# A change to a kernel

A Trainium2 kernel in Tile for eight cores. Each change is traced through the code before it is run; then its result is given, and at the end why.

## The inputs

From the reference program:

~~~python
kernel_name = 'mk_conv_seq_d2_conv_nchw512_101b3e'
~~~

The reference program's inputs, by name, type and shape, before any split over the cores:

~~~text
x: bfloat16 [8, 512, 32, 32]
L0_conv_gn_w: bfloat16 [512]
L0_conv_gn_b: bfloat16 [512]
L0_conv_qkv_w: bfloat16 [1536, 512]
L0_conv_qkv_b: bfloat16 [1536]
L0_conv_proj_w: bfloat16 [512, 512]
L0_conv_proj_b: bfloat16 [512]
L1_conv_wq: bfloat16 [512, 512]
L1_conv_wk: bfloat16 [512, 512]
L1_conv_wv: bfloat16 [512, 512]
L1_conv_wo: bfloat16 [512, 512]
L1_conv_ln_w: bfloat16 [512]
L1_conv_ln_b: bfloat16 [512]
~~~

## The kernel

This version passes the check below. Parts that the changes do not touch are left out, as marked.

~~~python
import numpy as np
from concourse import mybir, bass
from concourse.masks import make_identity
from concourse.libnrt import PhysicalAddress, get_dma_mask_from_physical, logical_to_physical_core_id
from concourse.kernels.custom_comms.operand import DstId, remote_transfer
BF = mybir.dt.bfloat16
F32 = mybir.dt.float32
FH = mybir.dt.float16
I32 = mybir.dt.int32
U8 = mybir.dt.uint8
AF = mybir.ActivationFunctionType
ALU = mybir.AluOpType
ET = mybir.EngineType
AX = mybir.AxisListType
PSUM = bass.MemoryType.PSUM
EPS = 1e-5
NPB = 8
def input_shard_spec():
    return {"x": (("core_a", "core_b", "hbm"), None, None, None)}
GROUPS = [(0, 0), (0, 1), (1, 0), (1, 1), (2, 0), (3, 0), (2, 1), (3, 1)]
def attention_order(tasks, amin=3, slack=2):
    S_COST, AV_COST, EXP, SW = 0.264, 0.264, 0.906, 0.109
# ... lines 23 to 84 left out
def kernel(tc, ins, outs):
# ... lines 86 to 93 left out
    rconst = np.tile(128.0 * (7 - np.arange(8)), (128, 1)).astype(np.float32)
    tabs = np.concatenate([gmat, trin, rconst, np.tile(np.arange(256), (128, 1))], axis=1).astype(np.float32)
    tabs_d = nc.inline_tensor(tabs, name="tabs_tab")
    from contextlib import ExitStack
    with ExitStack() as es:
        cp = es.enter_context(tc.tile_pool(name="const", bufs=1))
        ident = cp.tile([128, 128], BF, name="ident")
        identh = cp.tile([128, 128], FH, name="identh")
        identf = cp.tile([128, 128], F32, name="identf")
        onesf = cp.tile([128, 128], F32, name="onesf")
        onesb = cp.tile([128, 1], BF, name="onesb")
        nones = cp.tile([128, 1], BF, name="nones")
        tabs_t = cp.tile([128, 520], F32, name="tabs_t")
        G, trin_t, rconst_t, iotaf = tabs_t[:, 0:128], tabs_t[:, 128:256], tabs_t[:, 256:264], tabs_t[:, 264:520]
        iota = cp.tile([128, 256], BF, name="iota")
        epsc = cp.tile([128, 2], F32, name="epsc")
        dum = cp.tile([128, 2], F32, name="dum")
        vrows = cp.tile([32, 128], BF, name="vrows")
        vec = cp.tile([128, 24], F32, name="vec")
        bvr = cp.tile([128, 512], BF, name="bvr")
        pbr = cp.tile([128, 512], BF, name="pbr")
        lnb_b = cp.tile([128, 4, 128], BF, name="lnb_b")
        wprojT = cp.tile([128, 4, 512], BF, name="wprojT")
        wqT = cp.tile([128, 4, 512], BF, name="wqT")
        wkT = cp.tile([128, 4, 512], BF, name="wkT")
        wqc = cp.tile([128, 4, 512], FH, name="wqc")
        wkc = cp.tile([128, 4, 512], FH, name="wkc")
        wmean = cp.tile([128, 8], F32, name="wmean")
        woT = cp.tile([128, 4, 512], BF, name="woT")
        wvn = cp.tile([128, 4, 512], BF, name="wvn")
        wovT = cp.tile([128, 4, 512], BF, name="wovT")
        xTb = cp.tile([128, 8, 512], F32, name="xTb")
        attT = cp.tile([128, 4, 1024], FH, name="attT")
        x1Tb = cp.tile([128, 8, 512], BF, name="x1Tb")
        x1b = cp.tile([128, 4, 1024], BF, name="x1b")
        imp = cp.tile([128, 8], F32, name="imp")
        impc = cp.tile([128, 8], F32, name="impc")
        impm = cp.tile([128, 8], I32, name="impm")
        junk = cp.tile([128, 512], BF, name="junk")
        junka = cp.tile([128, 512], BF, name="junka")
        jd = cp.tile([128, 8, 128], BF, name="jd")
        impm8 = cp.tile([128, 1], U8, name="impm8")
        dcol = cp.tile([128, 1], F32, name="dcol")
        imprs = cp.tile([128, 512], F32, name="imprs")
        ownb = cp.tile([128, 8], F32, name="ownb")
        nlw = cp.tile([128, 4], F32, name="nlw")
        nb16 = cp.tile([128, 4], BF, name="nb16")
        onesm = cp.tile([128, 128], BF, name="onesm")
        bsq = cp.tile([128, 4], F32, name="bsq")
        D = [cp.tile([128, max(t, 1) * 128], BF, name=f"D{t}") for t in range(8)]
        own = cp.tile([128, 8], F32, name="own")
        dia = cp.tile([128, 8], F32, name="dia")
        lall = cp.tile([128, 64], F32, name="lall")
        dgp = es.enter_context(tc.tile_pool(name="dgp", bufs=8))
        col = lambda k, t: vec[:, k * 4 + t:k * 4 + t + 1]
        ap_es = ExitStack()
        ap = ap_es.enter_context(tc.tile_pool(name="attn", bufs=1))
        pp = ap_es.enter_context(tc.tile_pool(name="pbuf", bufs=NPB))
        atp = ap_es.enter_context(tc.tile_pool(name="attb", bufs=2))
        x_sb = ap.tile([128, 4, 1024], BF, name="x_sb")
        xT = ap.tile([128, 8, 512], BF, name="xT")
        h_sb = ap.tile([128, 4, 1024], FH, name="h_sb")
        wqkvT = ap.tile([128, 4, 1536], BF, name="wqkvT")
        QT = ap.tile([128, 4, 1024], FH, name="QT")
        KT = ap.tile([128, 4, 1024], FH, name="KT")
        vaug = ap.tile([128, 8, 8, 65], FH, name="vaug")
        stat = ap.tile([128, 3, 4], F32, name="stat")
        gsq = ap.tile([128, 4], F32, name="gsq")
        bs = ap.tile([128, 4, 2, 6], F32, name="bs")
        gv = ap.tile([128, 4], F32, name="gv")
        ga = ap.tile([128, 4], F32, name="ga")
        gb = ap.tile([128, 4], F32, name="gb")
        junk0 = ap.tile([128, 1024], BF, name="junk0")
# ... lines 167 to 189 left out
        for dst, src in ((wprojT, proj_w), (wkT, wk), (wqT, wq), (woT, wo)):
# ... lines 191 to 206 left out
        with ExitStack() as pes:
            sps = pes.enter_context(tc.tile_pool(name="s_ps", bufs=2, space=PSUM))
            aps = pes.enter_context(tc.tile_pool(name="a_ps", bufs=1, space=PSUM))
            fps = pes.enter_context(tc.tile_pool(name="f_ps", bufs=2, space=PSUM))
            fill = lambda: fps.tile([128, 512], F32, tag="f", name="fill")
            filb = lambda: fps.tile([128, 512], BF, tag="f", name="fillb")
            with tc.manual_schedule(engines={ET.PE, ET.Activation, ET.DVE}):
# ... lines 214 to 247 left out
                nc.scalar.activation(dum[:, 1:2], dum[:, 0:1], AF.Exp)
            def qk_task(kind, p, hf):
                ps = fill()
                base = 0 if kind == "q" else 512
                for k in range(4):
                    nc.tensor.matmul(ps[:], lhsT=wqkvT[:, k, base + p * 128:base + (p + 1) * 128],
                                     rhs=h_sb[:, k, hf * 512:(hf + 1) * 512], start=(k == 0), stop=(k == 3))
                if kind == "q" and p == 0 and hf == 0:
                    nc.scalar.activation(QT[:, p, 0:512], ps[:], AF.Identity, bias=col(2, p))
                elif kind == "q":
                    nc.vector.tensor_scalar(out=QT[:, p, hf * 512:(hf + 1) * 512], in0=ps[:], scalar1=col(2, p), scalar2=None, op0=ALU.add)
                else:
                    nc.vector.tensor_copy(out=KT[:, p, hf * 512:(hf + 1) * 512], in_=ps[:])
            def v_task(p, g):
                ps = fill()
                for j in range(4):
                    jt = 4 * g + j
                    for k in range(4):
                        nc.tensor.matmul(ps[:, j * 128:(j + 1) * 128], lhsT=h_sb[:, k, jt * 128:(jt + 1) * 128],
                                         rhs=wqkvT[:, k, 1024 + p * 128:1024 + (p + 1) * 128], start=(k == 0), stop=(k == 3))
                for j in range(4):
                    nc.vector.tensor_tensor(out=vaug[:, 4 * g + j, 2 * p:2 * p + 2, 0:64],
                                            in0=ps[:, j * 128:(j + 1) * 128].rearrange("p (a d) -> p a d", a=2),
                                            in1=bvr[:, p * 128:(p + 1) * 128].rearrange("p (a d) -> p a d", a=2), op=ALU.add)
            pts, accs, atts = {}, {}, {}
            def s_task(u):
                (p, hf), jt = GROUPS[u // 8], u % 8
                s = sps.tile([128, 2, 512], F32, tag="s", name="s")
                for a in range(2):
                    nc.tensor.matmul(s[:, a, :], lhsT=KT[64 * a:64 * a + 64, p, jt * 128:(jt + 1) * 128],
                                     rhs=QT[64 * a:64 * a + 64, p, hf * 512:(hf + 1) * 512], start=True, stop=True)
                pt = pp.tile([128, 2, 512], FH, tag="pt", name="pt")
                nc.scalar.activation(pt[:], s[:], AF.Exp, scale=0.125)
                pts[u] = pt
            def a_task(u):
                (p, hf), jt = GROUPS[u // 8], u % 8
                if jt == 0:
                    accs[u // 8] = [aps.tile([128, 4, 128], F32, tag=f"acc{a}", name=f"acc{a}") for a in range(2)]
                acc, pt = accs[u // 8], pts[u]
                for a in range(2):
                    for it in range(4):
                        nc.tensor.matmul(acc[a][:, it, 0:65], lhsT=pt[:, a, it * 128:(it + 1) * 128],
                                         rhs=vaug[:, jt, 2 * p + a, :], start=(jt == 0 and it == 0), stop=(jt == 7 and it == 3))
                if jt == 7:
                    att = atp.tile([128, 4, 2, 64], FH, tag="att", name="att")
# ... lines 293 to 295 left out
                    rl = atp.tile([128, 8], F32, tag="rl", name="rl")
                    nc.vector.reciprocal(out=rl[:], in_=lall[:, g8:g8 + 8])
                    for a in range(2):
                        nc.vector.tensor_tensor(out=att[:, :, a, :], in0=acc[a][:, :, 0:64],
                                                in1=rl[:, a * 4:a * 4 + 4].unsqueeze(2).to_broadcast([128, 4, 64]), op=ALU.mult)
                    atts[u // 8] = att
                    if u // 8 < 7:
                        attT_dma(u // 8)
            def attT_dma(g):
                p, hf = GROUPS[g]
                nc.sync.dma_start(out=attT[:, p, hf * 512:(hf + 1) * 512].rearrange("c (t i) -> c t i", t=4),
                                  in_=atts[g][:].rearrange("p t a d -> p (t a d)"), transpose=True)
            def attT_task(g):
                p, hf = GROUPS[g]
                ps = fps.tile([128, 512], FH, tag="f", name="fillh")
                for it in range(4):
                    nc.tensor.transpose(ps[:, it * 128:(it + 1) * 128], atts[g][:, it, :, :].rearrange("p a d -> p (a d)"), identh[:])
                for lo, hi in ((0, 128), (128, 512)):
                    nc.vector.tensor_copy(out=attT[:, p, hf * 512 + lo:hf * 512 + hi], in_=ps[:, lo:hi])
            def wcen_task(i, k):
                w, wc, m = ((wkT, wkc), (wqT, wqc))[i] + (wmean[:, 4 * i + k:4 * i + k + 1],)
                nc.vector.tensor_reduce(out=m, in_=w[:, k, :], axis=AX.X, op=ALU.add)
                nc.vector.tensor_scalar(out=m, in0=m, scalar1=1.0 / 512, scalar2=None, op0=ALU.mult)
                nc.vector.tensor_scalar(out=wc[:, k, :], in0=w[:, k, :], scalar1=m, scalar2=None, op0=ALU.subtract)
            pps = {}
            def proj_mm(t):
                pps[t] = fill()[:]
                for k in range(4):
                    nc.tensor.matmul(pps[t], lhsT=attT[:, k, t * 128:(t + 1) * 128], rhs=wprojT[:, k, :], start=(k == 0), stop=(k == 3))
            def proj_add(t):
                nc.vector.tensor_tensor(out=xTb[:, t, :], in0=pps[t], in1=xTb[:, t, :], op=ALU.add)
                nc.gpsimd.tensor_copy(out=x1Tb[:, t, :], in_=xTb[:, t, :])
                nc.sync.dma_start(out=x1b[:, :, t * 128:(t + 1) * 128], in_=x1Tb[:, t, :], transpose=True)
            def imp_sq(t):
                if t < 4:
                    nc.vector.scalar_tensor_tensor(out=junk[:], in0=xTb[:, t, :], scalar=1.0, in1=xTb[:, t, :], op0=ALU.mult, op1=ALU.mult,
                                                   accum_out=imp[:, t:t + 1])
                else:
                    nc.scalar.activation(junka[:], xTb[:, t, :], AF.Square, accum_out=imp[:, t:t + 1])
            def imp_guard(t):
                if t == 7:
                    nc.vector.tensor_scalar(out=impm8[:], in0=imp[:, t:t + 1], scalar1=3.4e38, scalar2=None, op0=ALU.is_le)
                    nc.vector.copy_predicated(impc[:, t:t + 1], impm8[:], imp[:, t:t + 1])
                else:
                    nc.gpsimd.tensor_scalar(out=impm[:, t:t + 1], in0=imp[:, t:t + 1], scalar1=3.4e38, scalar2=None, op0=ALU.is_le)
                    nc.gpsimd.tensor_tensor(out=impc[:, t:t + 1].bitcast(I32), in0=impm[:, t:t + 1], in1=imp[:, t:t + 1].bitcast(I32), op=ALU.mult)
            dgs = {}
            def imp_dg(t):
                dgs[t] = dgp.tile([128, 128], F32, tag="dg", name="dg")
                if t < 4:
                    nc.vector.tensor_scalar(out=dgs[t][:], in0=identf[:], scalar1=impc[:, t:t + 1], scalar2=None, op0=ALU.mult)
                else:
                    nc.scalar.activation(dgs[t][:], identf[:], AF.Copy, scale=impc[:, t:t + 1])
            def imp_row(t, ps):
                nc.tensor.matmul(ps[:, t % 4 * 128:(t % 4 + 1) * 128], lhsT=onesf[:], rhs=dgs[t][:], start=True, stop=True)
            def cmp_own(t, src, lo, hi, acc):
                nc.vector.tensor_scalar(out=D[t][:, lo:hi], in0=src, scalar1=impc[:, t:t + 1], scalar2=0.0,
                                        op0=ALU.is_ge, op1=ALU.add, accum_out=acc[:, t:t + 1])
            def cmp_dia(t, src):
                nc.vector.scalar_tensor_tensor(out=jd[:, t, :], in0=src, scalar=impc[:, t:t + 1],
                                               in1=trin_t, op0=ALU.subtract, op1=ALU.is_gt, accum_out=dia[:, t:t + 1])
            def row_task():
                ps = fill()
                for t in range(4):
                    imp_row(t, ps)
                nc.vector.tensor_copy(out=imprs[:], in_=ps[:])
            tasks, fns = [], {}
            first = {g: 8 * i for i, g in enumerate(GROUPS)}
            def add(name, fn, deadline=1000, after=None, dep=None, lat=0.0, ev=0.9, soft=1000):
                tasks.append(dict(name=name, cost=1.05, deadline=deadline, after=after, dep=dep, lat=lat, ev=ev, soft=soft))
                fns[name] = fn
            def add_qk(kind, p, hf, dl):
                add((kind, p, hf), lambda: qk_task(kind, p, hf), dl)
            def add_v(p, g, dl):
                add(("v", p, g), lambda: v_task(p, g), dl, ev=1.0)
            for p in range(4):
                f0, f1 = first[p, 0], first[p, 1]
# ... lines 373 to 378 left out
            for t in range(4):
                add(("proj", t), (lambda t: lambda: proj_mm(t))(t), after=5, lat=2.6, ev=0.7, soft=48)
            add(("row", 0), lambda: row_task(), dep=("proj", 3), lat=2.6, ev=0.7, soft=48)
            tasks.sort(key=lambda k: k["deadline"])
            order = attention_order(tasks)
            with tc.manual_schedule(engines={ET.PE, ET.Activation, ET.DVE}):
                aux = []
                for kind, arg in order:
                    if kind == "S":
                        s_task(arg)
                        if aux:
                            aux.pop(0)()
                    elif kind == "A":
                        a_task(arg)
                        if arg >= 24 and arg % 2 == 0 and arg < 40:
                            wcen_task((arg - 24) // 8, (arg - 24) // 2 % 4)
                        if arg == 40:
                            for k in range(4):
                                nc.vector.tensor_scalar(out=lnb_b[:, k, :], in0=onesf[:], scalar1=col(5, k), scalar2=-512.0 ** -0.5,
                                                        op0=ALU.mult, op1=ALU.mult)
                            nc.vector.tensor_scalar(out=nlw[:], in0=vec[:, 16:20], scalar1=-1.0, scalar2=None, op0=ALU.mult)
                            nc.vector.tensor_copy(out=nb16[:], in_=vec[:, 20:24])
                            nc.vector.scalar_tensor_tensor(out=bsq[:], in0=vec[:, 20:24], scalar=-512.0 ** -0.5, in1=vec[:, 20:24],
                                                           op0=ALU.mult, op1=ALU.mult)
                            ps = fill()
                            for k in range(4):
                                nc.tensor.matmul(ps[:, 0:1], lhsT=onesf[:], rhs=bsq[:, k:k + 1], start=(k == 0), stop=(k == 3))
                            nc.vector.tensor_copy(out=dcol[:], in_=ps[:, 0:1])
                    else:
                        if arg[0] == "row":
                            while aux:
                                aux.pop(0)()
                        fns[arg]()
                        if arg[0] == "proj":
                            t = arg[1]
                            proj_add(t)
                            imp_sq(t)
                            imp_guard(t)
                            if t:
                                imp_dg(t - 1)
                            if t == 3:
                                aux.append(lambda: imp_dg(3))
                        elif arg[0] == "row":
                            for t in range(4):
                                aux.append(lambda t=t: (cmp_dia(t, imprs[:, t * 128:(t + 1) * 128]),
                                                        cmp_own(t, imprs[:, 0:t * 128], 0, t * 128, own) if t else None))
                for t in range(4, 8):
                    if t % 2 == 0:
                        sp2 = sps.tile([128, 2, 512], F32, tag="s", name="s")
                    pps[t] = sp2[:, t % 2, :]
                def proj_part(t, lo, hi):
                    for k in range(lo, hi):
                        nc.tensor.matmul(pps[t], lhsT=attT[:, k, t * 128:(t + 1) * 128], rhs=wprojT[:, k, :], start=(k == 0), stop=(k == 3))
                proj_part(4, 0, 3)
                proj_part(5, 0, 3)
                attT_task(7)
                while aux:
                    aux.pop(0)()
                proj_part(6, 0, 3)
                for t in (4, 5, 6):
                    proj_part(t, 3, 4)
                    proj_add(t)
                proj_part(7, 0, 4)
        ap_es.close()
        lp = es.enter_context(tc.tile_pool(name="l1", bufs=1, reuse_waits="tile"))
        yb = lp.tile([128, 4, 1024], BF, name="yb")
        big = [lp.tile([128, 7, 512], BF, name=f"big{c}") for c in range(8)]
        xsel = lp.tile([128, 4, 256], BF, name="xsel")
        S = lp.tile([128, 8, 256], BF, name="S")
        ST = lp.tile([128, 2, 1024], BF, name="ST")
        rank = lp.tile([128, 8], F32, name="rank")
        k2T = lp.tile([128, 4, 256], BF, name="k2T")
        ksq = lp.tile([128, 4, 256], BF, name="ksq")
        q2T = lp.tile([128, 4, 256], BF, name="q2T")
        qsq = lp.tile([128, 4, 256], BF, name="qsq")
        vo = lp.tile([128, 2, 512], BF, name="vo")
        rkr = lp.tile([128, 256], F32, name="rkr")
        rq = lp.tile([128, 2], F32, name="rq")
        rk = lp.tile([128, 2], F32, name="rk")
        cst = lp.tile([128, 2], F32, name="cst")
        Cr = lp.tile([128, 256], F32, name="Cr")
        sc = lp.tile([128, 2, 256], F32, name="sc")
        smn = lp.tile([128, 2], F32, name="smn")
        rsum = lp.tile([128, 2], F32, name="rsum")
        rrs = lp.tile([128, 2], F32, name="rrs")
        P = lp.tile([128, 2, 256], BF, name="P")
        PT = lp.tile([128, 2, 256], BF, name="PT")
        delta = lp.tile([128, 2, 512], BF, name="delta")
        with ExitStack() as pes:
            wp = pes.enter_context(tc.tile_pool(name="w_ps", bufs=4, space=PSUM, reuse_waits="tile"))
            chp = pes.enter_context(tc.tile_pool(name="ch_ps", bufs=3, space=PSUM, reuse_waits="tile"))
            rp = pes.enter_context(tc.tile_pool(name="r_ps", bufs=1, space=PSUM, reuse_waits="tile"))
            work = lambda: wp.tile([128, 512], F32, tag="w", name="work")
            workt = lambda n, dt: wp.tile([128, n], dt, tag="w", name="workt")
            rps = rp.tile([128, 512], F32, name="rps")
            def rank_mm(t, lo, hi):
                for a in range(lo, hi):
                    nc.tensor.matmul(rps[:, a:a + 1], lhsT=D[t][:, a * 128:(a + 1) * 128], rhs=nones[:],
                                     start=(t == 1 and a == 0), stop=(t == 7 and a == 6))
            wps_ = {}
            def wov_mm(k):
                ps = wps_[k] = work()
                for m in range(4):
                    nc.tensor.matmul(ps[:], lhsT=wvn[:, m, k * 128:(k + 1) * 128], rhs=woT[:, m, :], start=(m == 0), stop=(m == 3))
            def wov_ev(k):
                nc.scalar.copy(out=wovT[:, k, :], in_=wps_[k][:])
            chunks = [(ot, hf) for hf in range(2) for ot in range(4)]
            chps = {}
            def chunk_wov(c, lo=0, hi=4):
                ot, hf = chunks[c]
                if lo == 0:
                    chps[c] = chp.tile([128, 512], F32, tag="ch", name="ch")
                ps = chps[c]
                for k in range(lo, hi):
                    nc.tensor.matmul(ps[:], lhsT=wovT[:, k, ot * 128:(ot + 1) * 128], rhs=x1b[:, k, hf * 512:(hf + 1) * 512],
                                     start=(k == 0), stop=False)
                if hi == 4:
                    nc.tensor.matmul(ps[:], lhsT=ident[:], rhs=x1b[:, ot, hf * 512:(hf + 1) * 512], start=False, stop=False)
            def chunk_fin(c):
                ot, hf = chunks[c]
                ps = chps[c]
                for s in range(2):
                    nc.tensor.matmul(ps[:], lhsT=delta[:, s, ot * 128:(ot + 1) * 128], rhs=ST[:, s, hf * 512:(hf + 1) * 512],
                                     start=False, stop=(s == 1))
                if c == 0:
                    nc.scalar.copy(out=yb[:, ot, 0:256], in_=ps[:, 0:256])
                    nc.vector.tensor_copy(out=yb[:, ot, 256:512], in_=ps[:, 256:512])
                else:
                    (nc.scalar.copy if c % 2 == 0 else nc.vector.tensor_copy)(out=yb[:, ot, hf * 512:(hf + 1) * 512], in_=ps[:])
            with tc.manual_schedule(engines={ET.PE, ET.Activation, ET.DVE, ET.Pool}):
                for t in (4, 5):
                    imp_sq(t)
                    imp_guard(t)
                imp_dg(4)
                imp_sq(6)
                imp_guard(6)
                imp_dg(5)
                cmp4 = lambda t: nc.vector.tensor_scalar(out=D[t][:, 0:512], in0=imprs[:], scalar1=impc[:, t:t + 1], scalar2=None, op0=ALU.is_ge)
                cnt = lambda t: nc.scalar.activation(junka[:], D[t][:, 0:512], AF.Copy, accum_out=own[:, t:t + 1])
                proj_add(7)
                imp_sq(7)
                imp_dg(6)
                r1 = work()
                imp_row(4, r1)
                imp_row(5, r1)
                wov_mm(0)
# ... lines 525 to 552 left out
                cmp_dia(6, r1[:, 256:384])
                nc.vector.tensor_tensor(out=own[:, 0:7], in0=rps[:, 0:7], in1=own[:, 0:7], op=ALU.add)
                cmp_dia(7, r1[:, 384:512])
                nc.vector.tensor_tensor(out=rank[:], in0=own[:], in1=dia[:], op=ALU.add)
                nc.scalar.activation(dum[:, 1:2], dum[:, 0:1], AF.Sqrt)
                wov_mm(3)
                wov_ev(3)
                gps_ = [work() for _ in range(2)]
                for t in range(8):
                    nc.vector.tensor_scalar(out=S[:, t, :], in0=iota[:], scalar1=rank[:, t:t + 1], scalar2=None, op0=ALU.is_equal)
                    for c in range(4):
                        nc.tensor.matmul(gps_[c // 2][:, (c % 2) * 256:(c % 2 + 1) * 256], lhsT=x1Tb[:, t, c * 128:(c + 1) * 128],
                                         rhs=S[:, t, :], start=(t == 0 and c % 2 == 0), stop=(t == 7 and c % 2 == 1))
                nc.vector.tensor_copy(out=xsel[:, 0:2, :], in_=gps_[0][:].rearrange("p (a n) -> p a n", a=2))
                nc.scalar.copy(out=xsel[:, 2:4, :], in_=gps_[1][:].rearrange("p (a n) -> p a n", a=2))
                def kq_mm(w, cc):
                    ps = work()
                    for c2 in range(2):
                        c = 2 * cc + c2
                        for k in range(4):
                            nc.tensor.matmul(ps[:, c2 * 256:(c2 + 1) * 256], lhsT=w[:, k, c * 128:(c + 1) * 128], rhs=xsel[:, k, :],
                                             start=(k == 0), stop=(k == 3))
                    return ps
                def square(dst, ps, cc):
                    nc.scalar.activation(dst[:, 2 * cc:2 * cc + 2, :].rearrange("p a n -> p (a n)"), ps[:], AF.Square)
                lnw = vec[:, 16:20]
                for s in range(2):
                    ps = workt(1024, BF)
                    for t in range(8):
                        nc.tensor.transpose(ps[:, t * 128:(t + 1) * 128], S[:, t, s * 128:(s + 1) * 128], ident[:])
                    nc.vector.tensor_copy(out=ST[:, s, :], in_=ps[:])
                kp, qp = [], []
                for cc in range(2):
                    kp.append(kq_mm(wkc, cc))
                    square(ksq, kp[cc], cc)
                    for c in (2 * cc, 2 * cc + 1):
                        nc.vector.tensor_scalar(out=k2T[:, c, :], in0=kp[cc][:, c % 2 * 256:(c % 2 + 1) * 256], scalar1=lnw[:, c:c + 1], scalar2=None, op0=ALU.mult)
                qp.append(kq_mm(wqc, 0))
                for j in range(2):
                    for k in range(4):
                        nc.tensor.matmul(rps[:, 10 + j:11 + j], lhsT=ksq[:, k, j * 128:(j + 1) * 128], rhs=onesb[:], start=(j == 0 and k == 0), stop=(j == 1 and k == 3))
                nc.scalar.activation(rk[:], rps[:, 10:12], AF.Sqrt, bias=epsc[:, 0:1], scale=1.0 / 512)
                nc.vector.reciprocal(out=rk[:], in_=rk[:])
                square(qsq, qp[0], 0)
                for c in (0, 1):
                    nc.scalar.activation(q2T[:, c, :], qp[0][:, c * 256:(c + 1) * 256], AF.Copy, scale=nlw[:, c:c + 1])
                dgk = []
                for j in range(2):
                    d = dgp.tile([128, 128], F32, tag="dg", name="dg")
                    nc.vector.tensor_scalar(out=d[:], in0=identf[:], scalar1=rk[:, j:j + 1], scalar2=None, op0=ALU.mult)
                    dgk.append(d)
                qp.append(kq_mm(wqc, 1))
                for j in range(2):
                    nc.tensor.matmul(rps[:, 256 + j * 128:384 + j * 128], lhsT=onesf[:], rhs=dgk[j][:], start=True, stop=True)
                for c in (2, 3):
                    nc.vector.tensor_scalar(out=q2T[:, c, :], in0=qp[1][:, c % 2 * 256:(c % 2 + 1) * 256], scalar1=nlw[:, c:c + 1], scalar2=None, op0=ALU.mult)
                square(qsq, qp[1], 1)
                nc.scalar.copy(out=rkr[:], in_=rps[:, 256:512])
                cps = work()
                for k in range(4):
                    nc.tensor.matmul(cps[:, 0:256], lhsT=lnb_b[:, k, :], rhs=k2T[:, k, :], start=(k == 0), stop=(k == 3))
                for i in range(2):
                    for k in range(4):
                        nc.tensor.matmul(rps[:, 12 + i:13 + i], lhsT=qsq[:, k, i * 128:(i + 1) * 128], rhs=onesb[:], start=(i == 0 and k == 0), stop=(i == 1 and k == 3))
                nc.scalar.activation(rq[:], rps[:, 12:14], AF.Sqrt, bias=epsc[:, 1:2])
                nc.vector.reciprocal(out=rq[:], in_=rq[:])
                sp = work()
                for i in range(2):
                    for k in range(4):
                        nc.tensor.matmul(sp[:, i * 256:(i + 1) * 256], lhsT=q2T[:, k, i * 128:(i + 1) * 128], rhs=k2T[:, k, :],
                                         start=(k == 0), stop=(k == 3))
                nc.vector.tensor_tensor(out=Cr[:], in0=cps[:, 0:256], in1=rkr[:], op=ALU.mult)
                for i in range(2):
                    for k in range(4):
                        nc.tensor.matmul(rps[:, 14 + i:15 + i], lhsT=q2T[:, k, i * 128:(i + 1) * 128], rhs=nb16[:, k:k + 1], start=(i == 0 and k == 0), stop=(i == 1 and k == 3))
                nc.scalar.activation(dum[:, 1:2], dum[:, 0:1], AF.Exp)
                vps_ = [work(), work()]
                for s in range(2):
                    for k in range(4):
                        nc.tensor.matmul(vps_[s][:], lhsT=xsel[:, k, s * 128:(s + 1) * 128], rhs=wovT[:, k, :], start=(k == 0), stop=(k == 3))
                for i in range(2):
                    nc.vector.scalar_tensor_tensor(out=sc[:, i, :], in0=sp[:, i * 256:(i + 1) * 256], scalar=rq[:, i:i + 1], in1=rkr[:],
                                                   op0=ALU.mult, op1=ALU.mult)
                for i in range(2):
                    nc.vector.scalar_tensor_tensor(out=cst[:, i:i + 1], in0=rps[:, 14 + i:15 + i], scalar=rq[:, i:i + 1], in1=dcol[:],
                                                   op0=ALU.mult, op1=ALU.add)
                for i in range(2):
                    nc.vector.scalar_tensor_tensor(out=sc[:, i, :], in0=sc[:, i, :], scalar=cst[:, i:i + 1], in1=Cr[:], op0=ALU.add, op1=ALU.add)
                nc.vector.tensor_scalar(out=sc[:], in0=sc[:], scalar1=-80.0, scalar2=80.0, op0=ALU.max, op1=ALU.min)
                for i in range(2):
                    nc.vector.tensor_reduce(out=smn[:, i:i + 1], in_=sc[:, i, :], axis=AX.X, op=ALU.min)
                    nc.scalar.activation(P[:, i, :], sc[:, i, :], AF.Exp, bias=smn[:, i:i + 1], scale=-1.0, accum_out=rsum[:, i:i + 1])
                nc.vector.tensor_copy(out=vo[:, 0, :], in_=vps_[0][:])
                nc.scalar.copy(out=vo[:, 1, :], in_=vps_[1][:])
                chunk_wov(0)
                ps = workt(512, BF)
                for i in range(2):
                    for j in range(2):
                        nc.tensor.transpose(ps[:, j * 256 + i * 128:j * 256 + (i + 1) * 128], P[:, i, j * 128:(j + 1) * 128], ident[:])
                nc.vector.reciprocal(out=rrs[:], in_=rsum[:])
                nc.vector.tensor_copy(out=PT[:].rearrange("p a n -> p (a n)"), in_=ps[:])
                chunk_wov(1, 0, 2)
                aps_ = [work() for _ in range(2)]
                for lo, hi in ((0, 128), (128, 512)):
                    for i in range(2):
                        for j in range(2):
                            nc.tensor.matmul(aps_[i][:, lo:hi], lhsT=PT[:, j, i * 128:(i + 1) * 128], rhs=vo[:, j, lo:hi], start=(j == 0), stop=(j == 1))
                    for i in range(2):
                        nc.vector.scalar_tensor_tensor(out=delta[:, i, lo:hi], in0=aps_[i][:, lo:hi], scalar=rrs[:, i:i + 1], in1=vo[:, i, lo:hi],
                                                       op0=ALU.mult, op1=ALU.subtract)
                    if lo == 0:
                        chunk_wov(1, 2, 4)
                        chunk_fin(0)
                for c in range(1, 8):
                    if c > 1:
                        chunk_wov(c)
                    chunk_fin(c)
            with tc.collective(replica_groups=[list(range(8))], shared_outs=[b[:] for b in big], sems=8) as cc:
                for arm in tc.SwitchCoreId([ET.Pool], n=256):
                    rnk = arm.logical % 8
                    dst = logical_to_physical_core_id(arm.logical - rnk, arm.node_id_4, trn_type="TRN2")
                    pa = PhysicalAddress.from_phys(dst)
                    if rnk == 0:
                        cc.wait_entry_barrier(synchronizes=[b[:] for b in big])
                        continue
                    m = get_dma_mask_from_physical(arm.pa.phys, dst)
                    es_ = [e for e in range(16) if m >> e & 1][:8]
                    for c, (ot, hf) in enumerate(chunks):
                        cc.remote_dma_fused([remote_transfer(
                            dst_ids=[DstId(rid=pa.rid, pnc=pa.pnc)], dma_engine_mask=sum(1 << e for e in es_),
                            remote_sem=cc.sems[c].sem, src=yb[:, ot, hf * 512:(hf + 1) * 512], dst=big[c][:, rnk - 1, :])])
                with tc.If(pid == 0):
                    of = out.rearrange("b c h w -> c b (h w)")
                    for c, (ot, hf) in enumerate(chunks):
                        rows, cols = slice(ot * 128, (ot + 1) * 128), slice(hf * 512, (hf + 1) * 512)
                        nc.sync.dma_start(out=of[rows, 0, cols], in_=yb[:, ot, cols])
                        cc.wait_inc(cc.sems[c], 56, acquire=[big[c][:]])
                        nc.sync.dma_start(out=of[rows, 1:8, cols], in_=big[c][:])
~~~

## The check

Each version is built for the chip and then run in the instruction-level simulator with its race detector on. The run must end, and the outputs must be finite and agree with the reference within bounds. A version can fail by a data race, a semaphore race, a deadlock, NaN or inf, wrong values, a read of memory that it has not written, or a refusal by the build. The simulator fills memory that was never written with NaN and refuses most reads of bytes that still belong to an earlier tile. Tile gives a tile its slot at its first write; tiles of one tag take their slots in the order in which the code first writes them, while other ready work may be reordered; a deadlock over slots is found when the kernel is built.

## Change 1, to the kernel above

~~~diff
--- before.py
+++ after.py
@@ -422,23 +422,30 @@
                             for t in range(4):
                                 aux.append(lambda t=t: (cmp_dia(t, imprs[:, t * 128:(t + 1) * 128]),
                                                         cmp_own(t, imprs[:, 0:t * 128], 0, t * 128, own) if t else None))
-                for t in range(4, 8):
-                    if t % 2 == 0:
-                        sp2 = sps.tile([128, 2, 512], F32, tag="s", name="s")
-                    pps[t] = sp2[:, t % 2, :]
+                sp2 = sps.tile([128, 2, 512], F32, tag="s", name="s")
+                sp3 = sps.tile([128, 2, 512], F32, tag="s", name="s")
+                pps[4], pps[5], pps[7] = sp2[:, 0, :], sp2[:, 1, :], sp3[:, 0, :]
                 def proj_part(t, lo, hi):
                     for k in range(lo, hi):
                         nc.tensor.matmul(pps[t], lhsT=attT[:, k, t * 128:(t + 1) * 128], rhs=wprojT[:, k, :], start=(k == 0), stop=(k == 3))
                 proj_part(4, 0, 3)
                 proj_part(5, 0, 3)
                 attT_task(7)
-                while aux:
-                    aux.pop(0)()
+                pps[6] = fill()[:]
                 proj_part(6, 0, 3)
                 for t in (4, 5, 6):
                     proj_part(t, 3, 4)
-                    proj_add(t)
                 proj_part(7, 0, 4)
+                proj_add(4)
+                proj_add(5)
+                for f in aux[:2]:
+                    f()
+                proj_add(6)
+                for f in aux[2:3]:
+                    f()
+                proj_add(7)
+                for f in aux[3:]:
+                    f()
         ap_es.close()
         lp = es.enter_context(tc.tile_pool(name="l1", bufs=1, reuse_waits="tile"))
         yb = lp.tile([128, 4, 1024], BF, name="yb")
@@ -447,6 +454,8 @@
         S = lp.tile([128, 8, 256], BF, name="S")
         ST = lp.tile([128, 2, 1024], BF, name="ST")
         rank = lp.tile([128, 8], F32, name="rank")
+        kraw = lp.tile([128, 4, 256], BF, name="kraw")
+        qraw = lp.tile([128, 4, 256], BF, name="qraw")
         k2T = lp.tile([128, 4, 256], BF, name="k2T")
         ksq = lp.tile([128, 4, 256], BF, name="ksq")
         q2T = lp.tile([128, 4, 256], BF, name="q2T")
@@ -470,7 +479,9 @@
             rp = pes.enter_context(tc.tile_pool(name="r_ps", bufs=1, space=PSUM, reuse_waits="tile"))
             work = lambda: wp.tile([128, 512], F32, tag="w", name="work")
             workt = lambda n, dt: wp.tile([128, n], dt, tag="w", name="workt")
-            rps = rp.tile([128, 512], F32, name="rps")
+            rps = rp.tile([128, 8], F32, name="rps")
+            rkp, rqp, bqp = (rp.tile([128, 2], F32, name=n) for n in ("rkp", "rqp", "bqp"))
+            row_ps = rp.tile([128, 256], F32, name="row_ps")
             def rank_mm(t, lo, hi):
                 for a in range(lo, hi):
                     nc.tensor.matmul(rps[:, a:a + 1], lhsT=D[t][:, a * 128:(a + 1) * 128], rhs=nones[:],
@@ -501,8 +512,7 @@
                     nc.tensor.matmul(ps[:], lhsT=delta[:, s, ot * 128:(ot + 1) * 128], rhs=ST[:, s, hf * 512:(hf + 1) * 512],
                                      start=False, stop=(s == 1))
                 if c == 0:
-                    nc.scalar.copy(out=yb[:, ot, 0:256], in_=ps[:, 0:256])
-                    nc.vector.tensor_copy(out=yb[:, ot, 256:512], in_=ps[:, 256:512])
+                    nc.scalar.copy(out=yb[:, ot, 0:512], in_=ps[:])
                 else:
                     (nc.scalar.copy if c % 2 == 0 else nc.vector.tensor_copy)(out=yb[:, ot, hf * 512:(hf + 1) * 512], in_=ps[:])
             with tc.manual_schedule(engines={ET.PE, ET.Activation, ET.DVE, ET.Pool}):
@@ -515,7 +525,6 @@
                 imp_dg(5)
                 cmp4 = lambda t: nc.vector.tensor_scalar(out=D[t][:, 0:512], in0=imprs[:], scalar1=impc[:, t:t + 1], scalar2=None, op0=ALU.is_ge)
                 cnt = lambda t: nc.scalar.activation(junka[:], D[t][:, 0:512], AF.Copy, accum_out=own[:, t:t + 1])
-                proj_add(7)
                 imp_sq(7)
                 imp_dg(6)
                 r1 = work()
@@ -573,68 +582,80 @@
                             nc.tensor.matmul(ps[:, c2 * 256:(c2 + 1) * 256], lhsT=w[:, k, c * 128:(c + 1) * 128], rhs=xsel[:, k, :],
                                              start=(k == 0), stop=(k == 3))
                     return ps
-                def square(dst, ps, cc):
-                    nc.scalar.activation(dst[:, 2 * cc:2 * cc + 2, :].rearrange("p a n -> p (a n)"), ps[:], AF.Square)
-                lnw = vec[:, 16:20]
-                for s in range(2):
+                fl = lambda t, cc: t[:, 2 * cc:2 * cc + 2, :].rearrange("p a n -> p (a n)")
+                def square(dst, src, cc):
+                    nc.scalar.activation(fl(dst, cc), fl(src, cc), AF.Square)
+                def scale_w(dst, src, cc, w):
+                    for c in (2 * cc, 2 * cc + 1):
+                        nc.vector.tensor_scalar(out=dst[:, c, :], in0=src[:, c, :], scalar1=w[:, c:c + 1], scalar2=None, op0=ALU.mult)
+                def st_task(s):
                     ps = workt(1024, BF)
                     for t in range(8):
                         nc.tensor.transpose(ps[:, t * 128:(t + 1) * 128], S[:, t, s * 128:(s + 1) * 128], ident[:])
-                    nc.vector.tensor_copy(out=ST[:, s, :], in_=ps[:])
-                kp, qp = [], []
-                for cc in range(2):
-                    kp.append(kq_mm(wkc, cc))
-                    square(ksq, kp[cc], cc)
-                    for c in (2 * cc, 2 * cc + 1):
-                        nc.vector.tensor_scalar(out=k2T[:, c, :], in0=kp[cc][:, c % 2 * 256:(c % 2 + 1) * 256], scalar1=lnw[:, c:c + 1], scalar2=None, op0=ALU.mult)
-                qp.append(kq_mm(wqc, 0))
+                    return ps
+                lnw = vec[:, 16:20]
+                ps = st_task(0)
+                nc.vector.tensor_copy(out=ST[:, 0, :], in_=ps[:])
+                kp = kq_mm(wkc, 0)
+                nc.vector.tensor_copy(out=fl(kraw, 0), in_=kp[:])
+                square(ksq, kraw, 0)
+                scale_w(k2T, kraw, 0, lnw)
+                kp = kq_mm(wkc, 1)
+                nc.scalar.copy(out=fl(kraw, 1), in_=kp[:])
+                square(ksq, kraw, 1)
+                scale_w(k2T, kraw, 1, lnw)
+                qp = kq_mm(wqc, 0)
+                nc.vector.tensor_copy(out=fl(qraw, 0), in_=qp[:])
+                square(qsq, qraw, 0)
+                scale_w(q2T, qraw, 0, nlw)
                 for j in range(2):
                     for k in range(4):
-                        nc.tensor.matmul(rps[:, 10 + j:11 + j], lhsT=ksq[:, k, j * 128:(j + 1) * 128], rhs=onesb[:], start=(j == 0 and k == 0), stop=(j == 1 and k == 3))
-                nc.scalar.activation(rk[:], rps[:, 10:12], AF.Sqrt, bias=epsc[:, 0:1], scale=1.0 / 512)
+                        nc.tensor.matmul(rkp[:, j:j + 1], lhsT=ksq[:, k, j * 128:(j + 1) * 128], rhs=onesb[:], start=(j == 0 and k == 0), stop=(j == 1 and k == 3))
+                nc.scalar.activation(rk[:], rkp[:], AF.Sqrt, bias=epsc[:, 0:1], scale=1.0 / 512)
+                qp = kq_mm(wqc, 1)
+                nc.scalar.copy(out=fl(qraw, 1), in_=qp[:])
                 nc.vector.reciprocal(out=rk[:], in_=rk[:])
-                square(qsq, qp[0], 0)
-                for c in (0, 1):
-                    nc.scalar.activation(q2T[:, c, :], qp[0][:, c * 256:(c + 1) * 256], AF.Copy, scale=nlw[:, c:c + 1])
                 dgk = []
                 for j in range(2):
                     d = dgp.tile([128, 128], F32, tag="dg", name="dg")
                     nc.vector.tensor_scalar(out=d[:], in0=identf[:], scalar1=rk[:, j:j + 1], scalar2=None, op0=ALU.mult)
                     dgk.append(d)
-                qp.append(kq_mm(wqc, 1))
                 for j in range(2):
-                    nc.tensor.matmul(rps[:, 256 + j * 128:384 + j * 128], lhsT=onesf[:], rhs=dgk[j][:], start=True, stop=True)
-                for c in (2, 3):
-                    nc.vector.tensor_scalar(out=q2T[:, c, :], in0=qp[1][:, c % 2 * 256:(c % 2 + 1) * 256], scalar1=nlw[:, c:c + 1], scalar2=None, op0=ALU.mult)
-                square(qsq, qp[1], 1)
-                nc.scalar.copy(out=rkr[:], in_=rps[:, 256:512])
+                    nc.tensor.matmul(row_ps[:, j * 128:(j + 1) * 128], lhsT=onesf[:], rhs=dgk[j][:], start=True, stop=True)
+                scale_w(q2T, qraw, 1, nlw)
+                square(qsq, qraw, 1)
+                nc.scalar.copy(out=rkr[:], in_=row_ps[:])
                 cps = work()
                 for k in range(4):
                     nc.tensor.matmul(cps[:, 0:256], lhsT=lnb_b[:, k, :], rhs=k2T[:, k, :], start=(k == 0), stop=(k == 3))
-                for i in range(2):
-                    for k in range(4):
-                        nc.tensor.matmul(rps[:, 12 + i:13 + i], lhsT=qsq[:, k, i * 128:(i + 1) * 128], rhs=onesb[:], start=(i == 0 and k == 0), stop=(i == 1 and k == 3))
-                nc.scalar.activation(rq[:], rps[:, 12:14], AF.Sqrt, bias=epsc[:, 1:2])
-                nc.vector.reciprocal(out=rq[:], in_=rq[:])
+                nc.vector.tensor_tensor(out=Cr[:], in0=cps[:, 0:256], in1=rkr[:], op=ALU.mult)
                 sp = work()
-                for i in range(2):
+                def score_mm(i):
                     for k in range(4):
                         nc.tensor.matmul(sp[:, i * 256:(i + 1) * 256], lhsT=q2T[:, k, i * 128:(i + 1) * 128], rhs=k2T[:, k, :],
                                          start=(k == 0), stop=(k == 3))
-                nc.vector.tensor_tensor(out=Cr[:], in0=cps[:, 0:256], in1=rkr[:], op=ALU.mult)
+                score_mm(0)
                 for i in range(2):
                     for k in range(4):
-                        nc.tensor.matmul(rps[:, 14 + i:15 + i], lhsT=q2T[:, k, i * 128:(i + 1) * 128], rhs=nb16[:, k:k + 1], start=(i == 0 and k == 0), stop=(i == 1 and k == 3))
+                        nc.tensor.matmul(rqp[:, i:i + 1], lhsT=qsq[:, k, i * 128:(i + 1) * 128], rhs=onesb[:], start=(i == 0 and k == 0), stop=(i == 1 and k == 3))
+                nc.scalar.activation(rq[:], rqp[:], AF.Sqrt, bias=epsc[:, 1:2])
+                nc.vector.reciprocal(out=rq[:], in_=rq[:])
+                score_mm(1)
+                for i in range(2):
+                    for k in range(4):
+                        nc.tensor.matmul(bqp[:, i:i + 1], lhsT=q2T[:, k, i * 128:(i + 1) * 128], rhs=nb16[:, k:k + 1], start=(i == 0 and k == 0), stop=(i == 1 and k == 3))
                 nc.scalar.activation(dum[:, 1:2], dum[:, 0:1], AF.Exp)
                 vps_ = [work(), work()]
                 for s in range(2):
                     for k in range(4):
                         nc.tensor.matmul(vps_[s][:], lhsT=xsel[:, k, s * 128:(s + 1) * 128], rhs=wovT[:, k, :], start=(k == 0), stop=(k == 3))
+                ps = st_task(1)
+                nc.scalar.copy(out=ST[:, 1, :], in_=ps[:])
                 for i in range(2):
                     nc.vector.scalar_tensor_tensor(out=sc[:, i, :], in0=sp[:, i * 256:(i + 1) * 256], scalar=rq[:, i:i + 1], in1=rkr[:],
                                                    op0=ALU.mult, op1=ALU.mult)
                 for i in range(2):
-                    nc.vector.scalar_tensor_tensor(out=cst[:, i:i + 1], in0=rps[:, 14 + i:15 + i], scalar=rq[:, i:i + 1], in1=dcol[:],
+                    nc.vector.scalar_tensor_tensor(out=cst[:, i:i + 1], in0=bqp[:, i:i + 1], scalar=rq[:, i:i + 1], in1=dcol[:],
                                                    op0=ALU.mult, op1=ALU.add)
                 for i in range(2):
                     nc.vector.scalar_tensor_tensor(out=sc[:, i, :], in0=sc[:, i, :], scalar=cst[:, i:i + 1], in1=Cr[:], op0=ALU.add, op1=ALU.add)
~~~

### Trace

1. The hunks in order.
   - Tail of attention: `sp2`, `sp3` (tag `s`), `pps[6] = fill()[:]` (tag `f`), `proj_add(4)` to `proj_add(7)` reordered with slices of `aux`.
   - Pool `l1`: new `kraw`, `qraw`, each `[128, 4, 256]` BF.
   - Pool `r_ps`: `rps` shrinks to `[128, 8]`; new PSUM tiles `rkp`, `rqp`, `bqp` of `[128, 2]` and `row_ps` of `[128, 256]`, all F32.
   - `chunk_fin(0)`: one ScalarE copy replaces a ScalarE and a VectorE half.
   - `proj_add(7)` leaves the second schedule.
   - Selection part: `kraw`/`qraw` are staged from PSUM, `st_task` is split in two, `score_mm` is split in two, and the `rps` columns 10 to 15 and 256 to 511 move to the new tiles.

2. Attention tail, PSUM slots. Before, `sp2` was made twice: t=4,5 and t=6,7. Now `sp2` carries t=4,5, `sp3[:, 0, :]` carries t=7 and t=6 goes to tag `f`. Tag `s` has 2 slots of 4096 B, so 2 banks each. `sp2` and `sp3` take the slots of the last two `s_task` tiles, whose readers are the ScalarE `Exp` instructions. Tag `f` has 2 slots: the order of first writes is some earlier fill, then `fillh` of `attT_task(7)`, then `pps[6]`. Can `pps[6]` wait on something behind it? `fillh` may use one slot and `pps[6]` the other, whose reader is an evacuation written earlier in VectorE's order. Neither waits on `proj_add(6)`, the only reader of `pps[6]`. No cycle shows.

3. Attention tail, `aux`. The list is `cmp_dia`/`cmp_own` for t=0..3, popped at S slots; how many remain depends on `attention_order`, partly left out. The slices `[:2]`, `[2:3]`, `[3:]` cover every remaining index exactly once, for 0 to 4 or more entries. They read `imprs`, written in `row_task` by `tensor_copy`, and `impc`. Since `row_task` runs in the loop, the writes precede. The four slices cannot run an entry twice, because nothing pops afterwards.

4. `proj_add(7)` moved. It reads `pps[7]` after `proj_part(7, 0, 4)`, writes `xTb[:, 7, :]`, and then `imp_sq(7)` reads that in the second schedule. Previously `pps[7]` was read after `ap_es.close()` and in the scope of `w_ps`; now the read is inside the scope of `s_ps`. The producer still comes before the consumer.

5. `kraw` and `qraw`, SBUF. Each is 4·256·2 = 2048 B per partition, 4 KiB together. Is the total within 5 KiB of the limit? The second-phase `l1` pool: `yb` 8, `big` 8·7 = 56, `xsel` 2, `S` 4, `ST` 4, new 4, `k2T`/`ksq`/`q2T`/`qsq` 8, `vo` 2, `rkr` 1, `Cr` 1, `sc` 2, `P` 1, `PT` 1, `delta` 2, about 96 KiB. The `const` pool: eight 4 KiB weight tiles 32, `xTb` 16, `attT` 8, `x1Tb` 8, `x1b` 8, `D` 29·256 B = 7.25, and the rest about 13, so some 92 KiB; `dgp` is 4. About 192 KiB stands against the roughly 208 KiB usable per partition that the Trainium skill's SBUF page gives. Printed tiles leave room.

6. Pool `r_ps`, the bank count. PSUM has 8 banks of 2 KiB per partition. The pools open together in this scope are:
   - `w_ps`, `bufs=4`, tag `w`, at most 512·4 = 2048 B (`workt(1024, BF)` is also 2048 B): 4 banks.
   - `ch_ps`, `bufs=3`, tag `ch`, 2048 B: 3 banks.
   - `r_ps`, `bufs=1`: before, one tile of 2048 B: 1 bank. The sum was 4+3+1 = 8, exactly all of PSUM.
   
   After, `r_ps` names five tiles: `rps`, `rkp`, `rqp`, `bqp`, `row_ps`. In bytes they need 32 + 8 + 8 + 8 + 1024 = 1080 B, which would fit in one bank if packed. Are they packed? PSUM tiles are padded to one bank, and two live tiles never share one. Each tag with `bufs=1` therefore takes a bank of its own.

7. Could the tags coincide? No `tag=` is given, so the tag follows the name: `rps`, three values of `n`, `row_ps`. That gives five tags and 4+3+5 = 12 banks, 24 KiB against 16 KiB. If the three tiles of the generator `(rp.tile([128, 2], F32, name=n) for n in ...)` shared one tag because of how they are written, `r_ps` would still have three tags: 4+3+3 = 10 banks. Both counts exceed 8. Is there a bank from elsewhere? The attention pools `s_ps` (4 banks), `a_ps` (2), `f_ps` (2) are closed with their `ExitStack` and already count as free here; even all 8 banks do not hold 10. `reuse_waits="tile"` concerns waiting for earlier tiles and adds no banks.

8. Step 7 can be tested against the first scope as a calibration: `s` is 2 slots of 2 banks, `acc0` and `acc1` are 2, `f` is 2, so 8. This fits exactly, with every tile there a whole number of banks or padded to one. The passing code also put all small columns of the second scope by hand into one `rps`, which fits the bank limit. The build meets the 12-bank demand when it places the pools, before any run.

9. The remaining places, briefly.
   - Order on tag `w`: `st_task(0)`, `kp`, `kp`, `qp`, `qp`, `cps`, `sp`, two `vps_`, `st_task(1)`. With 4 slots, the tile of `st_task(1)` takes the slot of `cps`, read by the `Cr` multiply, which VectorE meets before `rq`'s `reciprocal`. No wait points forward. The later `workt(512, BF)` takes the slot of `sp`, read by the first `sc` loop, written earlier. The two `aps_` take slots whose readers are also written earlier.
   - `score_mm(0)` and `score_mm(1)` share one bank, each with `start=(k == 0)`. The Trainium skill's PSUM page says that a starting matmul clears the has-written bits of the whole bank but not the data. Group 0 is finished when group 1 starts, so its values stay.
   - `rkp[:, j:j + 1]` starts only at j=0, k=0; column 1 finds its bits clear and overwrites. This holds for `rqp` and `bqp` too.
   - `ST[:, 1, :]` is written by ScalarE after `st_task(1)` and first read in `chunk_fin(0)`, later in the code.
   - `square(ksq, kraw, 0)` reads bytes written by the preceding `tensor_copy`; both halves of `kraw` and `qraw` are written before their reads. PSUM is read by VectorE and ScalarE only.
   - Lines 525 to 552 of the kernel are left out; whether they index `rps` above column 7 cannot be seen.

10. Weighing. The reordered tail and the staged copies show no race, cycle or unwritten read in the printed lines. The one certain fault is the PSUM demand of steps 6 and 7: 12 banks, or 10 on the most lenient reading, against 8. It is independent of the schedule and would be met first, at build time. The forecast is that the build refuses the kernel for lack of PSUM space.

Verdict before the run: the build refuses it (chance of passing: 5 in 100).

### Result

The version was refused by the build.

~~~text
ValueError: Not enough space for pool "r_ps" with 10 kb per partition, max_allocated=0 in MemoryType.PSUM. There was 1 banks left
Pool allocated at kernel.py:535
~~~

## Trying a fix

Steps 6 and 7 found this fault. The message's pool "r_ps" with 10 kb is their five one-bank tiles, and its 1 bank left is what `w_ps` and `ch_ps` spare. Packing the five as disjoint column ranges of one `[128, 512]` tile meets that limit and keeps the new schedule.

~~~diff
--- before.py
+++ after.py
@@ -480,7 +480,7 @@
             work = lambda: wp.tile([128, 512], F32, tag="w", name="work")
             workt = lambda n, dt: wp.tile([128, n], dt, tag="w", name="workt")
-            rps = rp.tile([128, 8], F32, name="rps")
-            rkp, rqp, bqp = (rp.tile([128, 2], F32, name=n) for n in ("rkp", "rqp", "bqp"))
-            row_ps = rp.tile([128, 256], F32, name="row_ps")
+            rps = rp.tile([128, 512], F32, name="rps")
+            rkp, rqp, bqp = (rps[:, o:o + 2] for o in (10, 12, 14))
+            row_ps = rps[:, 256:512]
             def rank_mm(t, lo, hi):
                 for a in range(lo, hi):
~~~

The pool needs one bank, so the count is 4 + 3 + 1 = 8. The new risk is the shared bank: each group's start clears its bits, but the groups of `rkp`, `row_ps`, `rqp` and `bqp` finish one before the next, and their data stay. Their readers wait for no later matmul. The extra 4 KiB of `l1` should fit. Left-out lines and the bfloat16 rounding of `kraw` and `qraw` remain small risks. Chance of passing: 86 in 100.

The patched version passed the check.

The run confirms that the patched version builds and passes the check; it was not run on a chip. The patch cures the fault for the check: `r_ps` now needs a single bank. It gives up the separate banks. Tile orders different engines' accesses to one bank, so the `rqp` matmuls wait for the `rkr` copy and the `bqp` matmuls for the `rq` activation. The staging and the reordered tail stay.

## Why change 1 failed

The deciding rule is that each PSUM tile is padded to a whole bank and, by default, each tile name is its own tag with its own `bufs` slots. The Trainium skill's PSUM page gives 8 banks of 2 KiB per partition. Before the change, packing by hand protected these lines: the small results and the row were columns 10 to 15 and 256 to 511 of one `rps`.

On a chip. The build refuses this version, so no program exists and nothing reaches a chip.

The trace in hindsight. Steps 6 and 7 decided it, and the message bears out their count of five tiles. Two details are wrong, neither in the deciding steps: step 3 speaks of four slices of `aux` where the code has three, `[:2]`, `[2:3]` and `[3:]`, and step 5's "about 13" KiB for the rest of `const` is nearer 14. Neither changes a conclusion.

Step 7's lenient reading, three tags and 10 banks, is ruled out by the message's size for the pool. The message gives no verdict on the tail or the `st_task(1)` order. The patched version keeps those parts, the order of tag `w` included, so for the check they are harmless.

Step 3 leaned on `attention_order`, partly left out, but covered every length of `aux`. Step 9's doubt about left-out lines indexing `rps` above column 7 is not settled by the patched version, since its `rps` has 512 columns.

To carry over. When a change splits one PSUM tile into several named tiles, count whole banks per tag times `bufs` over all pools open together, against 8. Small results that must be live in one bank at the same time need to be slices of one tile.
